# A change to a kernel

A Trainium2 kernel in raw Bass. Each change is traced through the code before it is run; then its result is given, and at the end why.

## The inputs

The reference program's inputs, by name, type and shape:

~~~text
x: float32 [32, 256, 256]
ctx_1024: float32 [32, 256, 256]
g_xattn: float32 [1]
g_ffn: float32 [1]
L0_xattn_Wq: float32 [256, 1024]
L0_xattn_Wkv: float32 [256, 2048]
L0_xattn_Wout: float32 [1024, 256]
L0_xattn_bout: float32 [256]
L0_ffn_ln1_g: float32 [256]
L0_ffn_ln1_b: float32 [256]
L0_ffn_w1: float32 [1024, 256]
L0_ffn_b1: float32 [1024]
L0_ffn_ln2_g: float32 [1024]
L0_ffn_ln2_b: float32 [1024]
L0_ffn_w2: float32 [256, 1024]
L0_ffn_b2: float32 [256]
~~~

## The kernel

This version passes the check below. Parts that the changes do not touch are left out, as marked.

~~~python
from contextlib import ExitStack
import concourse.bass as bass
from concourse import mybir
F32 = mybir.dt.float32
BF16 = mybir.dt.bfloat16
ALU = mybir.AluOpType
ACT = mybir.ActivationFunctionType
AX = mybir.AxisListType
P = 128
D = 256
H = 1024
KD = D // P
KH = H // P
T = 4
TOKENS = 32 * 256
S = TOKENS // (P * T)
LN_EPS = 1e-5
QEPS = 1e-5
QMAX = 127.0
ROUND = 1.5 * 2.0 ** 23
# ... lines 21 to 23 left out
def wait(engine, sem, value):
    if isinstance(value, int) and value <= 0:
        return
    engine.wait_ge(sem, value)
class Step:
    def __init__(self, i, u):
        self.i, self.u = i, u
        self.own = u
# ... lines 32 to 41 stand in the diff
    c_v = ctx_in.rearrange("b n d -> (b n) d").rearrange("(s p t) d -> s p (t d)", p=P, t=T)
    o_v = out.rearrange("b n d -> (b n) d").rearrange("(s p t) d -> s p (t d)", p=P, t=T)
    parts_dram = nc.dram_tensor("split_vectors", (4, NPROD, H), BF16, kind="Internal").ap()
    stack = ExitStack()
    with stack:
        def sb(name, shape, dt=F32):
            return stack.enter_context(nc.sbuf_tensor(name, shape, dt))
        def sem(name):
            return stack.enter_context(nc.semaphore(name))
        ident_f = sb("ident_f", [P, P])
        ident_b = sb("ident_b", [P, P], BF16)
        ones_f = sb("ones_f", [P, P])
        ones_b = sb("ones_b", [P, P], BF16)
        half_neg = sb("half_neg", [P, T])
        wvo = sb("wvo", [P, KD, D])
        w1T = sb("w1T", [P, KD, H], BF16)
        w2T = sb("w2T", [P, KH, D], BF16)
# ... lines 59 to 61 left out
        tg = sb("tg", [P, 2])
        deq1 = sb("deq1", [P, 1])
        deq1_inv = sb("deq1_inv", [P, 1])
        deq2 = sb("deq2", [P, 1])
        g1_bc = sb("g1_bc", [P, D])
        bl1_bc = sb("bl1_bc", [P, D])
        g2_bc = sb("g2_bc", [P, H])
        b2_bc = sb("b2_bc", [P, D])
# ... lines 70 to 72 left out
        bout_rows = sb("bout_rows", [P, D], BF16)
        b1_rows = sb("b1_rows", [P, T, H], BF16)
        ln2_rows = sb("ln2_rows", [P, T, H], BF16)
        x_in = sb("x_in", [P, 2, T * D])
        c_in = sb("c_in", [P, 2, T * D])
        ctxT = sb("ctxT", [P, T * KD * P])
        x1 = sb("x1", [P, 2, T, D])
        x1b = sb("x1b", [P, 2, T, D])
        res = sb("res", [P, 2, T, D])
        h1 = sb("h1", [P, T, D])
        q1 = sb("q1", [P, T, D])
        q1T = sb("q1T", [P, T * KD * P], BF16)
# ... lines 85 to 100 left out
        rstd2 = sb("rstd2", [P, 2, T])
# ... lines 102 to 104 left out
        rows = sb("rows", [P, P], BF16)
        amax2 = sb("amax2", [P, T])
        amax2_g = sb("amax2_g", [P, T])
        amax2_inv = sb("amax2_inv", [P, T])
        s2 = sb("s2", [P, T])
        d2 = sb("d2", [P, T])
        def lend(buffer, half, blocks):
            return buffer[:, 2 * half:2 * half + 2, :].rearrange("p t n -> p (t n)") \
                .rearrange("p (k n) -> p k n", k=blocks)
# ... lines 114 to 122 stand in the diff
        parts_out, rows_in, bout_in = sem("parts_out"), sem("rows_in"), sem("bout_in")
        consts, rows_zero, vec_zero = sem("consts"), sem("rows_zero"), sem("vec_zero")
        wv_turned, wv_copied = sem("wv_turned"), sem("wv_copied")
        wvo_done, wvo_copied = sem("wvo_done"), sem("wvo_copied")
        tanh_done = sem("tanh_done")
        prep = sem("prep")
        split_done = sem("split_done")
        wabs_done, wsum_done = sem("wabs_done"), sem("wsum_done")
        wround_done, wT_done, wT_copied = sem("wround_done"), sem("wT_done"), sem("wT_copied")
        wfactors = sem("wfactors")
        x_loaded = [sem("x_loaded0"), sem("x_loaded1")]
        c_loaded = [sem("c_loaded0"), sem("c_loaded1")]
        stored = [sem("stored0"), sem("stored1")]
        ctxT_done, ctxT_copied = sem("ctxT_done"), sem("ctxT_copied")
        attn_done, x1_done = sem("attn_done"), sem("x1_done")
# ... lines 138 to 140 left out
        q1_steps, q1_done = sem("q1_steps"), sem("q1_done")
        q1T_done, q1T_copied = sem("q1T_done"), sem("q1T_copied")
        hid_done, gelu_done = sem("hid_done"), sem("gelu_done")
        square_done, var2_done = sem("square_done"), sem("var2_done")
        rstd2_done, dev2_done = sem("rstd2_done"), sem("dev2_done")
        gain2_done, x1b_done = sem("gain2_done"), sem("x1b_done")
        corr_done, y_done, amax2_done = sem("corr_done"), sem("y_done"), sem("amax2_done")
        q2_steps, q2_done = sem("q2_steps"), sem("q2_done")
        q2T_done, q2T_copied = sem("q2T_done"), sem("q2T_copied")
        ffn_done, final_done = sem("ffn_done"), sem("final_done")
        split_steps = sem("split_steps")
        rows_done, rows_copied = sem("rows_done"), sem("rows_copied")
        def steps(engine, body):
            for step in range(-2, 4):
                body(Step(step // 2, step % 2), step)
            with engine.Fori(2, S // 2 - 1) as i:
                body(Step(i, 0))
                body(Step(i, 1))
            for step in range(S - 2, S + 2):
                body(Step(step // 2, step % 2), step)
        block = stack.enter_context(nc.Block())
# ... lines 162 to 171 stand in the diff
                wait(sp, final_done, finished)
                sp.dma_start(o_v[m].squeeze(0) if half else o_v[m],
                             res[:, parity, :, :].rearrange("p t d -> p (t d)")) \
                    .then_inc(stored[parity], 16)
            sp.dma_start(wv_raw[:, :, :], Wkv[:, H:2 * H].rearrange("(k p) n -> p k n", p=P)) \
                .then_inc(wv_in, 16)
            load(0, False, 0, 0)
            sp.dma_start(w1_raw[:, :, :], w1.rearrange("(k p) n -> p k n", p=P)).then_inc(w1_in, 16)
            sp.dma_start(w2_raw[:, :, :], w2.rearrange("(k p) n -> p k n", p=P)).then_inc(w2_in, 16)
# ... lines 181 to 183 left out
            with sp.Fori(0, S // 2 - 3) as j:
# ... lines 185 to 187 left out
            load(S - 1, False, 1, S - 2)
            for m in range(S - 6, S):
                store(m, False, m % 2, T * (m + 1))
            for parity in (0, 1):
                sp.wait_ge(stored[parity], 16 * (S // 2))
        @block.gpsimd
        def _(pool):
            nc.gpsimd.memset(ident_f[:, :], 0.0).then_inc(consts, 1)
# ... lines 196 to 198 left out
            nc.gpsimd.affine_select(out=ident_f[:, :], in_=ident_f[:, :], compare_op=ALU.not_equal,
# ... lines 200 to 202 left out
            nc.gpsimd.tensor_copy(ident_b[:, :], ident_f[:, :]).then_inc(consts, 1)
            nc.gpsimd.memset(ones_b[:, :], 1.0).then_inc(consts, 1)
            nc.gpsimd.memset(bout_rows[:, :], 0.0).then_inc(rows_zero, 1)
# ... lines 206 to 212 left out
            def body(st, step=None):
                def gain(t):
                    wait(pool, q2T_done, st.count(T, -1))
                    wait(pool, gelu_done, st.count(T, 0, t + 1))
                    nc.gpsimd.tensor_tensor(y[:, st.own, t, :], u[:, t, :], g2_bc[:, :],
                                            ALU.mult).then_inc(gain2_done, 1)
                def gain_and_bias():
                    wait(pool, n1_done, st.count(1, 1, 1))
                    nc.gpsimd.tensor_tensor(
                        h1[:, :, :], h1[:, :, :], g1_bc[:, :].unsqueeze(1).to_broadcast([P, T, D]),
                        ALU.mult).then_inc(h1_gain, 1)
                    wait(pool, h1_gain, st.count(1, 1, 1))
                    nc.gpsimd.tensor_tensor(
                        h1[:, :, :], h1[:, :, :], bl1_bc[:, :].unsqueeze(1).to_broadcast([P, T, D]),
# ... lines 227 to 253 stand in the diff
            act.dma_start(tg[:, 0:1], g_x.rearrange("(a n) -> a n", a=1).to_broadcast([P, 1])) \
                .then_inc(gates_in, 16)
            act.dma_start(tg[:, 1:2], g_f.rearrange("(a n) -> a n", a=1).to_broadcast([P, 1])) \
                .then_inc(gates_in, 16)
            act.wait_ge(vec_zero, 1)
            for n, v in enumerate((b1, ln2_g, ln2_b, bout)):
                act.dma_start(vec[n:n + 1, 0:v.shape[0]], v.rearrange("(a n) -> a n", a=1)) \
# ... lines 261 to 267 left out
            nc.scalar.activation(tg[:, :], tg[:, :], ACT.Tanh).then_inc(tanh_done, 1)
# ... lines 269 to 272 left out
            for n, slot in enumerate((slot_a, slot_b)):
                act.wait_ge(wv_turned, n + 1)
                nc.scalar.copy(wvT[:, 4 * n:4 * n + 4, :].rearrange("p k d -> p (k d)"), slot[:, :]) \
# ... lines 276 to 278 left out
            act.dma_start(bout_rows[0:NPART, :], parts_dram[3, 0:NPART, 0:D]).then_inc(bout_in, 16)
# ... lines 280 to 285 left out
            nc.scalar.copy(wvo[:, :, :].rearrange("p k d -> p (k d)"), slot_c[:, 0:KD * D]) \
                .then_inc(wvo_copied, 1)
            def weight_copies(w, dst):
                for n, slot in enumerate((slot_a, slot_b)):
                    act.wait_ge(wT_done, 2 * w + n + 1)
                    nc.scalar.activation(dst[n], slot[:, :], ACT.Copy, bias=-ROUND) \
                        .then_inc(wT_copied, 1)
            def body(st, step=None):
                def gelu(t):
                    wait(act, hid_done, st.count(T, 0, t + 1))
# ... lines 296 to 298 left out
                    nc.scalar.activation(u[:, t, :], (slot_b, slot_a)[t % 2][:, :], ACT.Gelu,
                                         scale=d1[:, t:t + 1], accum_out=usum[:, t:t + 1]) \
                        .then_inc(gelu_done, 1)
                def square(t):
                    wait(act, gelu_done, st.count(T, 0, t + 1))
                    wait(act, square_done, st.count(T, 0, t - 1) if t else st.count(T, 0))
                    nc.scalar.activation(junk[:, t % 2, :], u[:, t, :], ACT.Square, scale=-float(H),
# ... lines 306 to 312 stand in the diff
                    wait(act, q2T_done, st.count(T, -1, t + 1))
# ... lines 314 to 340 stand in the diff
                if st.has(-1):
# ... lines 342 to 357 stand in the diff
            dve.wait_ge(vec_in, 64)
            nc.vector.tensor_copy(vec_parts[:, 0, :], vec[:, :]).then_inc(prep, 1)
            dve.wait_ge(prep, 1)
            nc.vector.tensor_tensor(vec_rest[:, :], vec[:, :], vec_parts[:, 0, :], ALU.subtract) \
                .then_inc(prep, 1)
            dve.wait_ge(prep, 2)
            nc.vector.tensor_copy(vec_parts[:, 1, :], vec_rest[:, :]).then_inc(prep, 1)
# ... lines 365 to 371 left out
            nc.vector.tensor_scalar(b2_bc[:, :], b2_bc[:, :], tg[:, 1:2], None, ALU.mult) \
                .then_inc(wfactors, 1)
            def prepare_weights(w):
# ... lines 375 to 377 left out
                nc.vector.tensor_reduce(wsum[:, w:w + 1], raw, AX.X, ALU.add,
                                        apply_absolute_value=True).then_inc(wabs_done, 1)
                dve.wait_ge(wsum_done, w + 1)
                nc.vector.tensor_scalar(wmean[:, w:w + 1], slot_c[:, 512 * w:512 * w + 1],
                                        1.0 / (D * H), QEPS, ALU.mult, ALU.max).then_inc(prep, 1)
                dve.wait_ge(prep, base + 1)
                nc.vector.reciprocal(wscale[:, w:w + 1], wmean[:, w:w + 1]).then_inc(prep, 1)
                dve.wait_ge(prep, base + 2)
                nc.vector.tensor_scalar(raw, raw, wscale[:, w:w + 1], ROUND, ALU.mult, ALU.add) \
                    .then_inc(prep, 1)
                dve.wait_ge(prep, base + 3)
                nc.vector.tensor_scalar(raw, raw, ROUND + 1.0, ROUND - 1.0, ALU.min, ALU.max) \
                    .then_inc(wround_done, 1)
                if w == 0:
                    nc.vector.tensor_scalar(deq1_inv[:, :], wscale[:, 0:1], QMAX, None, ALU.mult)
                    nc.vector.tensor_scalar(deq1[:, :], wmean[:, 0:1], 1.0 / QMAX, None, ALU.mult) \
                        .then_inc(prep, 1)
                else:
                    nc.vector.tensor_scalar(deq2[:, :], wmean[:, 1:2], tg[:, 1:2], 1.0 / QMAX,
                                            ALU.mult, ALU.mult).then_inc(wfactors, 1)
            def body(st, step=None):
# ... lines 399 to 409 stand in the diff
                            parts_q[:, :, :, 3 * (n // 2):3 * (n // 2) + 3],
                            value[:, :, :].unsqueeze(3).to_broadcast(shape))
                    else:
                        value = (stat, rest)[n // 2]
                        op = nc.vector.tensor_tensor(rest[:, :, :], value[:, :, :],
                                                     parts_q[:, :, :, 3 * (n // 2)], ALU.subtract)
                    op.then_inc(split_steps, 1)
                def normalise(t):
                    if t == 0:
                        wait(dve, rstd1_done, st.count(1, 1, 1))
                    op = nc.vector.tensor_scalar(h1[:, t, :], x1[:, st.other, t, :],
                                                 mean1[:, t:t + 1], rstd1[:, t:t + 1],
                                                 ALU.subtract, ALU.mult)
                    if t == T - 1:
                        op.then_inc(n1_done, 1)
                def ln2_row(t):
# ... lines 426 to 457 stand in the diff
                def join_statistics(n):
                    wait(dve, norm_steps, st.count(4, 2, n + 1))
                    if n == 0:
                        nc.vector.tensor_tensor(mean1[:, :], bn[:, :, 1], bn[:, :, 4], ALU.add)
                        nc.vector.tensor_tensor(gap1[:, :], bn[:, :, 1], bn[:, :, 4], ALU.subtract)
                        nc.vector.tensor_tensor(var1[:, :], bn[:, :, 2], bn[:, :, 5], ALU.add) \
                            .then_inc(norm_steps, 1)
                    elif n == 1:
                        nc.vector.tensor_scalar(mean1[:, :], mean1[:, :], 0.5, None, ALU.mult)
                        nc.vector.tensor_tensor(gap1[:, :], gap1[:, :], gap1[:, :], ALU.mult) \
                            .then_inc(norm_steps, 1)
                    elif n == 2:
                        nc.vector.scalar_tensor_tensor(
                            out=var1[:, :], in0=gap1[:, :], scalar=D / 4.0, in1=var1[:, :],
                            op0=ALU.mult, op1=ALU.add).then_inc(norm_steps, 1)
                    else:
# ... lines 474 to 499 stand in the diff
                        wait(dve, h1_done, st.count(1, 1, 1))
                        nc.vector.tensor_reduce(amax1[:, :], h1[:, :, :], AX.X, ALU.max,
                                                apply_absolute_value=True).then_inc(q1_steps, 1)
                    elif n == 1:
                        wait(dve, q1_steps, st.count(4, 1, 1))
                        nc.vector.tensor_scalar(amax1[:, :], amax1[:, :], QEPS, None, ALU.max) \
                            .then_inc(q1_steps, 1)
                    elif n == 2:
                        wait(dve, q1_steps, st.count(4, 1, 2))
# ... lines 509 to 515 stand in the diff
                        nc.vector.tensor_scalar(d1[:, :], amax1[:, :], deq1[:, 0:1], None,
                                                ALU.mult).then_inc(q1_steps, 1)
# ... lines 518 to 531 stand in the diff
                def deviation():
                    wait(dve, rstd2_done, st.count(1, 0, 1))
                    nc.vector.tensor_tensor(stat[:, :, 1], var2[:, :], rstd2[:, st.own, :],
                                            ALU.mult).then_inc(dev2_done, 1)
                if step == -1:
                    prepare_weights(0)
                    dve.wait_ge(prep, 8)
                if step == 0:
                    prepare_weights(1)
# ... lines 541 to 572 stand in the diff
                    variance()
                for n in range(4):
                    if st.has(2):
# ... lines 576 to 586 stand in the diff
            pe.wait_ge(consts, 8)
            pe.wait_ge(wv_in, 16)
            for n, slot in enumerate((slot_a, slot_b)):
                for m in range(4):
                    for k in range(KD):
                        turned = nc.tensor.transpose(
                            slot[:, m * D + k * P:m * D + (k + 1) * P],
                            wv_raw[:, k, (4 * n + m) * P:(4 * n + m + 1) * P], ident_f[:, :])
                turned.then_inc(wv_turned, 1)
            pe.wait_ge(wout_in, 16)
            pe.wait_ge(wv_copied, 2)
            for k in range(KD):
                for m in range(KH):
                    product = nc.tensor.matmul(slot_c[:, k * D:(k + 1) * D],
                                               wvT[:, m, k * P:(k + 1) * P], wout_raw[:, m, :],
                                               start=(m == 0), stop=(m == KH - 1))
            product.then_inc(wvo_done, 1)
            def turn_weights(w, blocks):
                pe.wait_ge(wabs_done, w + 1)
                pe.wait_ge(wvo_copied, 1)
                nc.tensor.matmul(slot_c[:, 512 * w:512 * w + 1], ones_f[:, :], wsum[:, w:w + 1],
                                 start=True, stop=True).then_inc(wsum_done, 1)
                pe.wait_ge(wround_done, w + 1)
                for n, slot in enumerate((slot_a, slot_b)):
                    if w == 1:
                        pe.wait_ge(wT_copied, n + 1)
                    for j in range(8):
                        turned = nc.tensor.transpose(slot[:, j * P:(j + 1) * P], blocks(n, j),
# ... lines 615 to 666 stand in the diff
                        half = slice(512 * n, 512 * (n + 1))
                        nc.tensor.matmul(slot[:, half], rows[:, :], b1_rows[:, t, half],
                                         start=True, stop=False)
                        for k in range(KD):
                            product = nc.tensor.matmul(
                                slot[:, half], q1T[:, (t * KD + k) * P:(t * KD + k + 1) * P],
                                w1T[:, k, half], start=False, stop=(k == KD - 1))
                    product.then_inc(hid_done, 1)
# ... lines 675 to 681 stand in the diff
                    for k in range(KH):
                        turned = nc.tensor.transpose(slot[:, k * P:(k + 1) * P],
                                                     y[:, st.other, t, k * P:(k + 1) * P],
                                                     ident_f[:, :])
# ... lines 686 to 754 stand in the diff
        'L0_ffn_w2', 'L0_ffn_b2']
def kernel(**inputs):
    import numpy as _np
    import concourse.bacc as _bacc
    from concourse import mybir as _mybir
    from concourse.bass_utils import run_bass_kernel_spmd as _run
    nc = _bacc.Bacc("TRN2", target_bir_lowering=False, num_devices=1)
# ... lines 762 to 772 left out
~~~

## The check

Each version is built for the chip and then run in the instruction-level simulator with its race detector on. The run must end, and the outputs must be finite and agree with the reference within bounds. A version can fail by a data race, a semaphore race, a deadlock, NaN or inf, wrong values, a read of memory that it has not written, or a refusal by the build. The simulator fills memory that was never written with NaN and refuses most reads of bytes that still belong to an earlier tile.

## Change 1, to the kernel above

~~~diff
--- before.py
+++ after.py
@@ -32,10 +32,12 @@
         self.other = 1 - u
     def has(self, d):
         return not isinstance(self.i, int) or 0 <= 2 * self.i + self.u + d < S
-    def count(self, per, d, extra=0):
-        return self.i * (2 * per) + (per * (self.u + d) + extra)
+    def count(self, per, d, extra=0, most=S):
+        n = self.i * (2 * per) + (per * (self.u + d) + extra)
+        return min(n, per * most) if isinstance(n, int) else n
     def pairs(self, d):
-        return self.i * 16 + 16 * (d // 2 + 1)
+        return min(16 * (self.i + d // 2 + 1), 8 * S) if isinstance(self.i, int) \
+            else self.i * 16 + 16 * (d // 2 + 1)
 def block_kernel(nc, x, ctx_in, g_x, g_f, Wkv, Wout, bout, ln1_g, ln1_b, w1, b1, ln2_g, ln2_b, w2, b2,
                  out):
     x_v = x.rearrange("b n d -> (b n) d").rearrange("(s p t) d -> s p (t d)", p=P, t=T)
@@ -114,9 +116,10 @@
         wv_raw, wout_raw = lend(u, 0, KD), lend(u, 1, KH)
         w1_raw, w2_raw = lend(y[:, 1, :, :], 0, KH), lend(y[:, 1, :, :], 1, KD)
         wvT = lend(y[:, 0, :, :], 0, KH)
-        slot_a, slot_b, slot_c, slot_q = [
-            stack.enter_context(nc.psum_tensor(n, [P, 1024], F32))
-            for n in ("slot_a", "slot_b", "slot_c", "slot_q")]
+        slot_a, slot_b, slot_c = [stack.enter_context(nc.psum_tensor(n, [P, 1024], F32))
+                                  for n in ("slot_a", "slot_b", "slot_c")]
+        bank_q = stack.enter_context(nc.psum_tensor("bank_q", [P, 512], F32))
+        bank_f = stack.enter_context(nc.psum_tensor("bank_f", [P, 512], F32))
         parts_q = parts[:, :, 0:3 * NPROD].rearrange("p t (q j) -> p t q j", q=3)
         wv_in, wout_in, w1_in, w2_in = sem("wv_in"), sem("wout_in"), sem("w1_in"), sem("w2_in")
         gates_in, vec_in, bc_in = sem("gates_in"), sem("vec_in"), sem("bc_in")
@@ -162,10 +165,10 @@
         @block.sync
         def _(sp):
             def load(m, half, parity, released):
-                wait(sp, ctxT_done, released)
+                wait(sp, ctxT_done, released * 2)
                 sp.dma_start(c_in[:, parity, :], c_v[m].squeeze(0) if half else c_v[m]) \
                     .then_inc(c_loaded[parity], 16)
-                wait(sp, x1_done, released)
+                wait(sp, x1_done, released * 2)
                 sp.dma_start(x_in[:, parity, :], x_v[m].squeeze(0) if half else x_v[m]) \
                     .then_inc(x_loaded[parity], 16)
             def store(m, half, parity, finished):
@@ -227,27 +230,29 @@
                         ALU.add).then_inc(h1_done, 1)
                 def residual_and_bias():
                     wait(pool, wfactors, 1)
-                    wait(pool, x1_done, st.count(1, 0, 1))
+                    wait(pool, x1_done, st.count(2, 0, 2))
                     wait(pool, final_done, st.count(T, -1))
                     nc.gpsimd.tensor_tensor(
                         x1b[:, st.own, :, :], x1[:, st.own, :, :],
                         b2_bc[:, :].unsqueeze(1).to_broadcast([P, T, D]), ALU.add) \
                         .then_inc(x1b_done, 1)
+                if st.has(0):
+                    residual_and_bias()
                 if st.has(1):
                     gain_and_bias()
                 if st.has(0):
                     gain(0)
-                    residual_and_bias()
                     gain(1)
-                    gain(2)
                     wait(pool, var2_done, st.count(1, 0, 1))
                     nc.gpsimd.tensor_tensor(rstd2[:, st.own, :], var2[:, :], half_neg[:, :],
                                             ALU.pow).then_inc(rstd2_done, 1)
-                    gain(3)
+                    gain(2)
                 if st.has(2):
                     wait(pool, var1_done, st.count(1, 2, 1))
                     nc.gpsimd.tensor_tensor(rstd1[:, :], var1[:, :], half_neg[:, :], ALU.pow) \
                         .then_inc(rstd1_done, 1)
+                if st.has(0):
+                    gain(3)
             steps(pool, body)
         @block.scalar
         def _(act):
@@ -306,7 +311,7 @@
                                          bias=usum[:, t:t + 1], accum_out=usq[:, t:t + 1]) \
                         .then_inc(square_done, 1)
                 def quantise(t):
-                    wait(act, q2_steps, st.count(5, -1, 5))
+                    wait(act, q2_steps, st.count(10, -1, 5 * (t // 2) + 5))
                     nc.scalar.activation(y[:, st.other, t, :], y[:, st.other, t, :], ACT.Copy,
                                          scale=s2[:, t:t + 1], bias=ROUND).then_inc(q2_done, 1)
                 def take_turned(t):
@@ -314,27 +319,33 @@
                     wait(act, ffn_done, st.count(T, -1, max(t - 1, 0)))
                     nc.scalar.activation(q2T[:, t % 2, :], (slot_b, slot_a)[t % 2][:, :],
                                          ACT.Copy, bias=-ROUND).then_inc(q2T_copied, 1)
+                def take_context(h):
+                    half = slice(512 * h, 512 * (h + 1))
+                    wait(act, ctxT_done, st.count(2, 2, h + 1))
+                    wait(act, attn_done, st.count(2, 1, h + 1))
+                    nc.scalar.copy(ctxT[:, half], bank_q[:, :]).then_inc(ctxT_copied, 1)
+                def take_first(h):
+                    half = slice(512 * h, 512 * (h + 1))
+                    wait(act, q1T_done, st.count(2, 1, h + 1))
+                    wait(act, hid_done, st.count(T, 0, 2 * h + 2))
+                    nc.scalar.activation(q1T[:, half], bank_q[:, :], ACT.Copy, bias=-ROUND) \
+                        .then_inc(q1T_copied, 1)
                 if st.has(2):
-                    wait(act, ctxT_done, st.count(1, 2, 1))
-                    wait(act, attn_done, st.count(1, 2))
-                    nc.scalar.copy(ctxT[:, :], slot_q[:, :]).then_inc(ctxT_copied, 1)
+                    take_context(0)
                 if step == -1:
                     weight_copies(0, [w1T[:, k, :] for k in range(KD)])
                 if step == 0:
                     weight_copies(1, [w2T[:, 4 * n:4 * n + 4, :].rearrange("p k d -> p (k d)")
                                       for n in range(2)])
-                if st.has(0) or st.has(-1):
-                    wait(act, rows_done, st.count(1, 0, 1))
-                    wait(act, corr_done, st.count(T, -1))
-                    wait(act, hid_done, st.count(T, 0))
-                    nc.scalar.copy(rows[:, :], slot_b[:, 0:P // 2].bitcast(BF16)) \
-                        .then_inc(rows_copied, 1)
                 if st.has(0):
                     gelu(0)
                     gelu(1)
                     square(0)
                     gelu(2)
                     square(1)
+                if st.has(2):
+                    take_context(1)
+                if st.has(0):
                     gelu(3)
                     square(2)
                     square(3)
@@ -342,16 +353,20 @@
                     quantise(0)
                     quantise(1)
                     take_turned(0)
+                    take_turned(1)
                     quantise(2)
-                    take_turned(1)
                     quantise(3)
                     take_turned(2)
                     take_turned(3)
                 if st.has(1):
-                    wait(act, q1T_done, st.count(1, 1, 1))
-                    wait(act, hid_done, st.count(T, 1) if st.has(0) else 0)
-                    nc.scalar.activation(q1T[:, :], slot_q[:, :], ACT.Copy, bias=-ROUND) \
-                        .then_inc(q1T_copied, 1)
+                    take_first(0)
+                    take_first(1)
+                if st.has(1) or st.has(0):
+                    wait(act, rows_done, st.count(1, 1, 1, S + 1))
+                    wait(act, corr_done, st.count(T, 0))
+                    wait(act, hid_done, st.count(T, 1))
+                    nc.scalar.copy(rows[:, :], slot_b[:, 0:P // 2].bitcast(BF16)) \
+                        .then_inc(rows_copied, 1)
             steps(act, body)
         @block.vector
         def _(dve):
@@ -399,11 +414,11 @@
                 def split(n):
                     shape = [P, T, 3, NPART]
                     if n == 0:
-                        wait(dve, dev2_done, st.count(1, 0))
-                        wait(dve, q1_steps, st.count(4, 0, 4) if st.has(0) else 0)
-                        wait(dve, rows_done, st.count(1, 0))
+                        wait(dve, dev2_done, st.count(1, 1))
+                        wait(dve, q1_steps, st.count(4, 1, 4))
+                        wait(dve, rows_done, st.count(1, 1, 0, S + 1))
                     else:
-                        wait(dve, split_steps, st.count(5, 0, n))
+                        wait(dve, split_steps, st.count(5, 1, n, S + 1))
                     if n % 2 == 0:
                         value = (stat, rest, rest)[n // 2]
                         op = nc.vector.tensor_copy(
@@ -426,32 +441,37 @@
                     row = y[:, st.other, t, :]
                     wait(dve, corr_done, st.count(T, -1, t + 1))
                     wait(dve, gain2_done, st.count(T, -1, t + 1))
-                    nc.vector.tensor_tensor(row, row, (slot_c if t else slot_a)[:, :], ALU.add) \
+                    nc.vector.tensor_tensor(row, row, slot_c[:, :], ALU.add) \
                         .then_inc(y_done, 1)
                 def ln2_max(t):
                     wait(dve, y_done, st.count(T, -1, t + 1))
                     nc.vector.tensor_reduce(amax2[:, t:t + 1], y[:, st.other, t, :], AX.X, ALU.max,
                                             apply_absolute_value=True).then_inc(amax2_done, 1)
-                def final(pair):
-                    wait(dve, ffn_done, st.count(T, -2, 2 * pair + 2))
-                    wait(dve, x1b_done, st.count(1, -2, 1))
-                    wait(dve, stored[st.own], st.pairs(-4))
+                def final(d, pair):
+                    parity = st.own if d == -2 else st.other
+                    wait(dve, ffn_done, st.count(T, d, 2 * pair + 2))
+                    if pair == 0:
+                        wait(dve, x1b_done, st.count(1, d, 1))
+                        wait(dve, stored[parity],
+                             st.pairs(-4) if d == -2 else st.pairs(-2 if st.u else -4))
                     for t in (2 * pair, 2 * pair + 1):
                         nc.vector.scalar_tensor_tensor(
-                            out=res[:, st.own, t, :], in0=slot_c[:, D * t:D * (t + 1)],
-                            scalar=d2[:, t:t + 1], in1=x1b[:, st.own, t, :], op0=ALU.mult,
+                            out=res[:, parity, t, :], in0=bank_f[:, D * (t % 2):D * (t % 2 + 1)],
+                            scalar=d2[:, t:t + 1], in1=x1b[:, parity, t, :], op0=ALU.mult,
                             op1=ALU.add).then_inc(final_done, 1)
-                def residual():
-                    wait(dve, attn_done, st.count(1, 2, 1))
-                    wait(dve, x_loaded[st.own], st.pairs(2))
-                    wait(dve, x1b_done, st.count(1, 0, 1) if st.has(0) else 0)
+                def residual(h):
+                    wait(dve, attn_done, st.count(2, 2, h + 1))
+                    if h == 0:
+                        wait(dve, x_loaded[st.own], st.pairs(2))
+                        wait(dve, x1b_done, st.count(1, 0, 1))
                     nc.vector.scalar_tensor_tensor(
-                        out=x1[:, st.own, :, :].rearrange("p t d -> p (t d)"), in0=slot_q[:, :],
-                        scalar=tg[:, 0:1], in1=x_in[:, st.own, :], op0=ALU.mult, op1=ALU.add) \
+                        out=x1[:, st.own, 2 * h:2 * h + 2, :].rearrange("p t d -> p (t d)"),
+                        in0=bank_q[:, :], scalar=tg[:, 0:1],
+                        in1=x_in[:, st.own, 512 * h:512 * (h + 1)], op0=ALU.mult, op1=ALU.add) \
                         .then_inc(x1_done, 1)
                 def statistics(t):
-                    if t == 0:
-                        wait(dve, x1_done, st.count(1, 2, 1))
+                    if t % 2 == 0:
+                        wait(dve, x1_done, st.count(2, 2, t // 2 + 1))
                     op = nc.vector.bn_stats(bn[:, t, :], x1[:, st.own, t, :])
                     if t == T - 1:
                         op.then_inc(norm_steps, 1)
@@ -474,26 +494,29 @@
                         nc.vector.tensor_scalar(var1[:, :], var1[:, :], (1.0 + LN_EPS) / D,
                                                 LN_EPS * LN_EPS, ALU.mult, ALU.add) \
                             .then_inc(var1_done, 1)
-                def second_scales(n):
+                def second_scales(pair, n):
+                    two = slice(2 * pair, 2 * pair + 2)
                     if n == 0:
-                        wait(dve, amax2_done, st.count(T, -1, T))
+                        wait(dve, amax2_done, st.count(T, -1, 2 * pair + 2))
                         wait(dve, rstd2_done, st.count(1, -1, 1))
-                        nc.vector.tensor_tensor(amax2_g[:, :], amax2[:, :], rstd2[:, st.other, :],
-                                                ALU.mult).then_inc(q2_steps, 1)
+                        nc.vector.tensor_tensor(amax2_g[:, two], amax2[:, two],
+                                                rstd2[:, st.other, two], ALU.mult) \
+                            .then_inc(q2_steps, 1)
                     elif n == 1:
-                        wait(dve, q2_steps, st.count(5, -1, 1))
-                        nc.vector.tensor_scalar(amax2_g[:, :], amax2_g[:, :], QEPS, None, ALU.max) \
+                        wait(dve, q2_steps, st.count(10, -1, 5 * pair + 1))
+                        nc.vector.tensor_scalar(amax2_g[:, two], amax2_g[:, two], QEPS, None,
+                                                ALU.max).then_inc(q2_steps, 1)
+                    elif n == 2:
+                        wait(dve, q2_steps, st.count(10, -1, 5 * pair + 2))
+                        nc.vector.reciprocal(amax2_inv[:, two], amax2_g[:, two]) \
                             .then_inc(q2_steps, 1)
-                    elif n == 2:
-                        wait(dve, q2_steps, st.count(5, -1, 2))
-                        nc.vector.reciprocal(amax2_inv[:, :], amax2_g[:, :]).then_inc(q2_steps, 1)
-                        nc.vector.tensor_scalar(d2[:, :], amax2_g[:, :], deq2[:, 0:1], None,
+                        nc.vector.tensor_scalar(d2[:, two], amax2_g[:, two], deq2[:, 0:1], None,
                                                 ALU.mult).then_inc(q2_steps, 1)
                     else:
-                        wait(dve, q2_steps, st.count(5, -1, 4))
+                        wait(dve, q2_steps, st.count(10, -1, 5 * pair + 4))
                         nc.vector.scalar_tensor_tensor(
-                            out=s2[:, :], in0=amax2_inv[:, :], scalar=QMAX,
-                            in1=rstd2[:, st.other, :], op0=ALU.mult, op1=ALU.mult) \
+                            out=s2[:, two], in0=amax2_inv[:, two], scalar=QMAX,
+                            in1=rstd2[:, st.other, two], op0=ALU.mult, op1=ALU.mult) \
                             .then_inc(q2_steps, 1)
                 def first_scales(n):
                     if n == 0:
@@ -509,7 +532,7 @@
                         nc.vector.reciprocal(amax1_inv[:, :], amax1[:, :]).then_inc(q1_steps, 1)
                     else:
                         wait(dve, q1_steps, st.count(4, 1, 3))
-                        wait(dve, gelu_done, st.count(T, 1) if st.has(0) else 0)
+                        wait(dve, gelu_done, st.count(T, 1))
                         nc.vector.tensor_scalar(s1[:, :], amax1_inv[:, :], QMAX, None, ALU.mult)
                         nc.vector.tensor_scalar(stat[:, :, 2], amax1_inv[:, :], deq1_inv[:, 0:1],
                                                 None, ALU.mult)
@@ -518,14 +541,14 @@
                 def quantise(t):
                     if t == 0:
                         wait(dve, q1_steps, st.count(4, 1, 4))
-                        wait(dve, q1T_done, st.count(1, 1))
+                        wait(dve, q1T_done, st.count(2, 1))
                     op = nc.vector.tensor_scalar(q1[:, t, :], h1[:, t, :], s1[:, t:t + 1],
                                                  ROUND, ALU.mult, ALU.add)
-                    if t == T - 1:
+                    if t % 2 == 1:
                         op.then_inc(q1_done, 1)
                 def variance():
                     wait(dve, square_done, st.count(T, 0, T))
-                    wait(dve, split_steps, st.count(5, 0, 5))
+                    wait(dve, split_steps, st.count(5, 0, 5, S + 1))
                     nc.vector.tensor_scalar(stat[:, :, 0], usum[:, :], -1.0 / H, None, ALU.mult)
                     nc.vector.tensor_scalar(var2[:, :], usq[:, :], 1.0 / float(H) ** 3, LN_EPS,
                                             ALU.mult, ALU.add).then_inc(var2_done, 1)
@@ -541,32 +564,37 @@
                     dve.wait_ge(wfactors, 2)
                 if step == -2:
                     dve.wait_ge(tanh_done, 1)
-                if st.has(0) or st.has(-1):
-                    for n in range(5):
-                        split(n)
                 if st.has(1):
                     for t in range(T):
                         normalise(t)
                 if st.has(-1):
                     ln2_row(0)
                 if st.has(-2):
-                    final(0)
-                    final(1)
+                    final(-2, 1)
                 if st.has(-1):
                     ln2_max(0)
-                    for t in range(1, T):
-                        ln2_row(t)
-                        if t < T - 1:
-                            ln2_max(t)
+                    ln2_row(1)
+                    ln2_max(1)
                 if st.has(2):
-                    residual()
-                if st.has(-1):
-                    ln2_max(T - 1)
-                for n in range(T):
+                    residual(0)
+                for n in range(4):
                     if st.has(-1):
-                        second_scales(n)
-                    if st.has(2):
+                        second_scales(0, n)
+                    if st.has(2) and n < 2:
                         statistics(n)
+                if st.has(-1):
+                    ln2_row(2)
+                    ln2_max(2)
+                    ln2_row(3)
+                if st.has(2):
+                    residual(1)
+                if st.has(-1):
+                    ln2_max(3)
+                for n in range(4):
+                    if st.has(-1):
+                        second_scales(1, n)
+                    if st.has(2) and n < 2:
+                        statistics(n + 2)
                 if st.has(1):
                     first_scales(0)
                 if st.has(0):
@@ -576,11 +604,16 @@
                         join_statistics(n)
                     if st.has(1) and n > 0:
                         first_scales(n)
+                if st.has(-1):
+                    final(-1, 0)
                 if st.has(1):
                     for t in range(T):
                         quantise(t)
                 if st.has(0):
                     deviation()
+                if st.has(1) or st.has(0):
+                    for n in range(5):
+                        split(n)
             steps(dve, body)
         @block.tensor
         def _(pe):
@@ -615,52 +648,53 @@
                                                      ident_f[:, :])
                     turned.then_inc(wT_done, 1)
             def body(st, step=None):
-                def turn_context():
-                    wait(pe, c_loaded[st.own], st.pairs(2))
-                    wait(pe, q1T_copied, st.count(1, 1))
-                    wait(pe, x1_done, st.count(1, 2))
-                    for b in range(T * KD):
-                        turned = nc.tensor.transpose(slot_q[:, b * P:(b + 1) * P],
-                                                     c_in[:, st.own, b * P:(b + 1) * P],
+                def turn_context(h):
+                    if h == 0:
+                        wait(pe, c_loaded[st.own], st.pairs(2))
+                        wait(pe, q1T_copied, st.count(2, 1))
+                        wait(pe, x1_done, st.count(2, 2))
+                    else:
+                        wait(pe, x1_done, st.count(2, 2, 1))
+                    for b in range(T * KD // 2):
+                        c = h * T * KD // 2 + b
+                        turned = nc.tensor.transpose(bank_q[:, b * P:(b + 1) * P],
+                                                     c_in[:, st.own, c * P:(c + 1) * P],
                                                      ident_f[:, :])
                     turned.then_inc(ctxT_done, 1)
-                def attention(t):
-                    if t == 0:
-                        wait(pe, ctxT_copied, st.count(1, 2, 1))
-                    acc = slot_q[:, t * D:(t + 1) * D]
-                    nc.tensor.matmul(acc, ones_b[:, :], bout_rows[:, :], start=True, stop=False)
-                    for k in range(KD):
-                        b = t * KD + k
-                        product = nc.tensor.matmul(acc, ctxT[:, b * P:(b + 1) * P], wvo[:, k, :],
-                                                   start=False, stop=(k == KD - 1))
-                    if t == T - 1:
-                        product.then_inc(attn_done, 1)
+                def attention(h):
+                    wait(pe, ctxT_copied, st.count(2, 2, h + 1))
+                    for t in (2 * h, 2 * h + 1):
+                        acc = bank_q[:, (t % 2) * D:(t % 2 + 1) * D]
+                        nc.tensor.matmul(acc, ones_b[:, :], bout_rows[:, :], start=True, stop=False)
+                        for k in range(KD):
+                            b = t * KD + k
+                            product = nc.tensor.matmul(acc, ctxT[:, b * P:(b + 1) * P],
+                                                       wvo[:, k, :], start=False,
+                                                       stop=(k == KD - 1))
+                    product.then_inc(attn_done, 1)
                 def turn_statistics():
-                    wait(pe, q2T_copied, st.count(T, -1))
-                    wait(pe, split_steps, st.count(5, 0, 5))
+                    wait(pe, q2T_copied, st.count(T, -1, 3))
+                    wait(pe, gelu_done, st.count(T, 0, 3))
+                    wait(pe, split_steps, st.count(5, 1, 5, S + 1))
                     nc.tensor.transpose(slot_b[:, 0:P // 2].bitcast(BF16),
                                         parts[:, :, :].rearrange("p t r -> p (t r)"),
                                         ident_b[:, :]).then_inc(rows_done, 1)
-                def correction(t):
-                    slot = slot_c if t else slot_a
-                    if t == 0:
-                        wait(pe, rows_copied, st.count(1, 0, 1))
-                    elif t == 1:
-                        wait(pe, final_done, st.count(T, -1))
-                    else:
-                        wait(pe, y_done, st.count(T, -1, t))
+                def correction(d, t):
+                    wait(pe, rows_copied, st.count(1, d + 1, 1, S + 1))
+                    wait(pe, y_done, st.count(T, d, t))
                     for n in range(2):
-                        terms = nc.tensor.matmul(slot[:, 512 * n:512 * (n + 1)], rows[:, :],
+                        terms = nc.tensor.matmul(slot_c[:, 512 * n:512 * (n + 1)], rows[:, :],
                                                  ln2_rows[:, t, 512 * n:512 * (n + 1)],
                                                  start=True, stop=True)
                     terms.then_inc(corr_done, 1)
                 def hidden(t):
                     slot = (slot_b, slot_a)[t % 2]
+                    if t % 2 == 0:
+                        wait(pe, q1T_copied, st.count(2, 0, t // 2 + 1))
                     if t == 0:
-                        wait(pe, q1T_copied, st.count(1, 0, 1))
-                        wait(pe, rows_copied, st.count(1, 0, 1))
+                        wait(pe, rows_copied, st.count(1, 0, 1, S + 1))
                     elif t == 1:
-                        wait(pe, y_done, st.count(T, -1, 1) if st.has(-1) else 0)
+                        wait(pe, q2T_copied, st.count(T, -1))
                     else:
                         wait(pe, gelu_done, st.count(T, 0, t - 1))
                     for n in range(2):
@@ -675,7 +709,7 @@
                 def turn_second(t):
                     slot = (slot_b, slot_a)[t % 2]
                     if t < 2:
-                        wait(pe, gelu_done, st.count(T, 0, t + 3) if st.has(0) else 0)
+                        wait(pe, gelu_done, st.count(T, 0, t + 3))
                     else:
                         wait(pe, q2T_copied, st.count(T, -1, t - 1))
                     wait(pe, q2_done, st.count(T, -1, t + 1))
@@ -686,69 +720,76 @@
                     turned.then_inc(q2T_done, 1)
                 def second_product(t):
                     wait(pe, q2T_copied, st.count(T, -1, t + 1))
-                    wait(pe, y_done, st.count(T, -1, T))
+                    if t % 2 == 0:
+                        wait(pe, final_done, st.count(T, -1, t))
                     for k in range(KH):
-                        product = nc.tensor.matmul(slot_c[:, t * D:(t + 1) * D],
+                        product = nc.tensor.matmul(bank_f[:, (t % 2) * D:(t % 2 + 1) * D],
                                                    q2T[:, t % 2, k * P:(k + 1) * P], w2T[:, k, :],
                                                    start=(k == 0), stop=(k == KH - 1))
                     product.then_inc(ffn_done, 1)
-                def turn_first():
-                    wait(pe, q1_done, st.count(1, 1, 1))
-                    wait(pe, x1_done, st.count(1, 2, 1) if st.has(2) else 0)
-                    for b in range(T * KD):
+                def turn_first(h):
+                    wait(pe, q1_done, st.count(2, 1, h + 1))
+                    if h == 0:
+                        wait(pe, x1_done, st.count(2, 3))
+                    else:
+                        wait(pe, q1T_copied, st.count(2, 1, 1))
+                    for b in range(T * KD // 2):
+                        c = h * T * KD // 2 + b
                         turned = nc.tensor.transpose(
-                            slot_q[:, b * P:(b + 1) * P],
-                            q1[:, b // KD, (b % KD) * P:(b % KD + 1) * P], ident_f[:, :])
+                            bank_q[:, b * P:(b + 1) * P],
+                            q1[:, c // KD, (c % KD) * P:(c % KD + 1) * P], ident_f[:, :])
                     turned.then_inc(q1T_done, 1)
                 if st.has(2):
-                    turn_context()
+                    turn_context(0)
                 if step == -2:
                     pe.wait_ge(wvo_copied, 1)
                     pe.wait_ge(bout_in, 16)
                 if step == -1:
                     turn_weights(0, lambda n, j: w1_raw[:, j, n * P:(n + 1) * P])
                 if step == 0:
+                    pe.wait_ge(rows_copied, 1)
                     turn_weights(1, lambda n, j: w2_raw[:, j % KD, (4 * n + j // KD) * P:
                                                         (4 * n + j // KD + 1) * P])
                     pe.wait_ge(wT_copied, 4)
                     pe.wait_ge(rows_in, 16 * 2 * T)
-                if st.has(0) or st.has(-1):
-                    turn_statistics()
-                if st.has(-1):
-                    correction(0)
                 if st.has(0):
                     hidden(0)
+                    hidden(1)
                 if st.has(2):
                     attention(0)
-                if st.has(0):
-                    hidden(1)
+                if st.has(-1):
+                    correction(-1, 1)
+                if st.has(0):
+                    hidden(2)
+                if st.has(2):
+                    turn_context(1)
+                if st.has(-1):
+                    correction(-1, 2)
+                if st.has(0):
+                    hidden(3)
                 if st.has(2):
                     attention(1)
                 if st.has(-1):
-                    correction(1)
-                if st.has(0):
-                    hidden(2)
-                if st.has(2):
-                    attention(2)
-                if st.has(-1):
-                    correction(2)
-                if st.has(0):
-                    hidden(3)
-                if st.has(-1):
-                    correction(3)
-                if st.has(2):
-                    attention(3)
-                if st.has(-1):
+                    correction(-1, 3)
                     turn_second(0)
                     turn_second(1)
                     second_product(0)
+                    second_product(1)
                     turn_second(2)
-                    second_product(1)
                     turn_second(3)
+                if st.has(1):
+                    turn_first(0)
+                    turn_first(1)
+                if st.has(-1):
                     second_product(2)
+                if st.has(1) or st.has(0):
+                    if step == -1:
+                        pe.wait_ge(wT_copied, 2)
+                    turn_statistics()
+                if st.has(0):
+                    correction(0, 0)
+                if st.has(-1):
                     second_product(3)
-                if st.has(1):
-                    turn_first()
             steps(pe, body)
 _INS = ['x', 'ctx_1024', 'g_xattn', 'g_ffn', 'L0_xattn_Wkv', 'L0_xattn_Wout', 'L0_xattn_bout',
         'L0_ffn_ln1_g', 'L0_ffn_ln1_b', 'L0_ffn_w1', 'L0_ffn_b1', 'L0_ffn_ln2_g', 'L0_ffn_ln2_b',
~~~

### Trace

1. Hunks in order.
 - `count` gains a cap `per * most`; `pairs` gains a cap `8 * S`, with S = 8192/512 = 16.
 - PSUM: `slot_q` (2 banks) becomes `bank_q` and `bank_f`, one bank each; total 6+2 = 8 banks, as before.
 - SP `load`: waits on `ctxT_done` and `x1_done` doubled.
 - Pool: `residual_and_bias` first, `gain(3)` last.
 - ACT: halved `take_context`/`take_first`, reordered quantise, `rows` copy moved to the end.
 - DVE: `split` moved a step earlier to the tail; `final` split over two steps; halved residual, scales and quantise.
 - PE: halved context, attention and first turn; `correction` on `slot_c` only, with `correction(0,0)` at the tail; `second_product` into `bank_f`.

2. Counts. Per-step numbers: g = 2i+u. In the Python steps, i is an int and the cap applies; in the Fori, i runs from 2 to 6, g = 4..13, and the cap is skipped. With d at most 3, `count(2,3)` at g=13 gives 32 = 2*16, equal to the cap. `count(1,2,1)` gives 16. The loop therefore never needs the cap.
 `st.has` inside the loop returns True; d=-2 gives 2..11 and d=2 gives 6..15, all valid.

3. `pairs`. c_loaded with d=2: 16*(i+2); for tile g+2 of parity u the number of same-parity tiles is i+2. Correct. For d = -2 the code gives `pairs(-4)` = 16*(i-1) stores for tile g-2, which is same-parity index i-1, so all i-1 earlier stores; `final(-2,1)`, being pair 1, does not make this wait. Correct. `final(-1,0)`: tile g-1, parity `other`. For u=1 the tile is 2i, index i, needing i stores: `pairs(-2)` = 16*i. For u=0 the tile is 2i-1, index i-1, needing 16*(i-1): `pairs(-4)`. Correct. Only pair 0 waits; pair 1 of that tile follows on DVE one step later, after the same store wait.

4. SP. `load(..., released)` doubles its number. `load(S - 1, False, 1, S - 2)`: tile 15 reuses the buffer of tile 13, so 14 tiles must be done; released = 14, doubled to 28. The loop calls are left out; the expression `released * 2` works on an int or a register expression. `c_in` is read by `turn_context`, whose second increment comes from the last transpose of half 1. PE completes matmuls in order, so 28 covers tile 13. Closed.

5. Startup, g=-2 (tile 0 context). PE: `turn_context(0)` waits c_loaded 16, `q1T_copied` count(2,1) = 2*(-1) = -2, skipped; x1_done 0. `bank_q` is written and ctxT_done=1. ACT `take_context(0)` waits 1 and attn_done count(2,1,1) = -1, skipped. PE next waits `wvo_copied` and `bout_in`, then `attention(0)` (ctxT_copied 1) overwrites `bank_q` after the copy. DVE `residual(0)` waits attn 1, then x1_done=1. `turn_context(1)` waits x1_done 1. ACT `take_context(1)`: ctxT_done 2, attn_done count(2,1,2)=0. `attention(1)` waits ctxT_copied 2; `residual(1)` waits attn 2.
 In attention both t columns share a bank, `start=True` on each; the first group is closed before the second opens, so the cleared bits matter to nothing. At has(1): tile -1, absent. Nothing else runs. x1b_done count(1,0,1) = -1, skipped.

6. g=-1 (tile 1 context, tile 0 first quantisation). PE: `turn_context(0)` needs q1T_copied count(2,1)=0 and x1_done count(2,2)=2. Then `turn_weights(0)` uses slots a, b, c. Then attention(0), turn_context(1), attention(1).
 DVE at -1: `prepare_weights(0)`, wait prep 8, normalise tile 0 (rstd1 from g=-2), `residual(0)`. Does the DVE wait in `prepare_weights` for `wsum_done`, which PE gives only after `turn_context(0)`? From DVE that one needs only x1_done 2, from step -2. No cycle.
 Then first_scales, quantise: q1_done 1, 2. PE `turn_first(0)`: q1_done count(2,1,1)=1, x1_done count(2,3)=2*2=4, met by both residuals of tile 1. ACT `take_first(0)` waits q1T_done 1 and hid_done count(4,0,2) = -2. PE turn_first(1) waits q1T_copied 1. Good.

7. Tail at g=-1: `split(0..4)`. n=0 waits dev2_done count(1,1)=0, q1_steps count(4,1,4)=4, rows_done count(1,1)=0. It reads `stat`: column 2 from first_scales(3), columns 0 and 1 belong to tile -1, with nothing written by this body. Is `stat` initialised? The memory zeroing lines are left out. The before code split at g=0, also before any `variance` or `deviation` had run for a tile, so the same columns were read; any memset of `stat` on Pool must precede that. The new split comes after `first_scales(0)`, which waits h1_done, a Pool increment from inside `body`, after all Pool preparation was issued. The Trainium skill warns that Pool instructions do not synchronise across cores, but h1_done rests on each core working through its own share in order, so it covers earlier Pool work. If the memset is on DVE instead, its wait is unseen.

8. `turn_statistics` at g=-1 waits wT_copied 2, split_steps count(5,1,5)=5; q2T_copied and gelu negative. It writes `slot_b`, free after weight copy 0. ACT's final copy waits rows_done 1 and sets rows_copied 1. At g=0 PE waits rows_copied 1 before `turn_weights(1)`, protecting `slot_b`.
 ACT at g=0 runs `take_context(0)` then `weight_copies(1)`, before gelu; PE does turn_context(0), turn_weights(1), hidden(0). DVE `prepare_weights(1)` precedes any wait on them. `w2_raw` lies in y parity 1. Pool at g=0 writes y[:,0]. `wvT` there was consumed by `wvo_done`, preceding w1T. Closed.

9. g=0 through the cross-engine order. PE `hidden(0)`: q1T_copied 1, rows_copied 1, writes slot_b. hidden(1): q1T_copied covered? It uses t=1, q1T columns 256..511, half 0: yes. slot_a: `q2T_copied` count(4,-1) = -4; weight copies waited by wT_copied 4. hidden(2): q1T_copied 2, gelu 1. `attention(0)` waits ctxT_copied; ACT issued that before gelu. `turn_context(1)` waits x1_done from DVE residual(0). ACT after gelu(2), square(1) takes context 1, needing ctxT_done; then gelu(3). PE hidden(3) needs gelu 2. No cycle.

10. Steady step, g=5 (tile 4 second part, tile 6 first product, tile 7 context).
 PE: turn_context(0) needs q1T_copied 2*6=12, x1_done 14. hidden(0) of tile 5 writes `slot_b`, needs q1T_copied 11 and rows_copied 6. Rows copy g=4 is number 6 (first at -1), reached at the end of ACT g=4, which was after all four q2T copies of tile 3. hidden(1) into slot_a needs q2T_copied 16: tiles 0..3 complete. attention(0); correction(-1,1): rows_copied count(1,0,1)=6, y_done 17.
 `rows` hazard: correction(-1,1..3) at g=5 reads the rows copied at g=4, number 6. Those rows must carry tile 4's ln2 statistics and tile 5's b1 term. split at g=4 ran after tile 4's `variance`, `deviation` and tile 5's scales. hidden of tile 5 uses the same. Both match. The next `rows` copy at g=5 waits corr_done count(4,0)=20 (tiles 0..4) and hid_done count(4,1)=24 (tiles 0..5). Good.

11. correction(0,0) at the tail of g=4 writes `slot_c` for tile 4: waits y_done count(4,0,0)=16, so the previous readers are done. `ln2_row(0)` at g=5 waits corr_done 17 and gain2_done 17. Pool gain(0) at g=4 gave it. y parity: g=4 writes own; g=5 reads other. Good. correction(-1,1) waits y_done 17, so row 0 was consumed.

12. `gain(t)` of g=5 writes y[:,1], waiting q2T_done count(4,-1)=16, tile 3 turned. Good. Pool order: residual_and_bias at g=5 writes x1b[own] for tile 5, waiting final_done count(4,-1)=16, meaning tiles 0..3 fully final. Tile 3's pair 1 final is DVE `final(-2,1)` at g=5, early; it waits ffn_done count(4,-2,4)=16. DVE before it runs normalise at g=5 (waits rstd1_done count(1,1,1)=7) and ln2_row(0) (gain2_done 17, corr_done 17). rstd1_done 7 was issued by Pool at g=4, before gain(3). None depends on Pool g=5. But `gain_and_bias` now follows residual_and_bias: h1 only needed at first_scales, later than final. No cycle.

13. d2 and bank_f. second_product(0,1) of tile 4 at g=5: final_done count(4,-1,0)=16. second_product(2) waits final_done 18, produced by DVE `final(-1,0)` at g=5. PE reaches second_product(2) after turn_first(0,1), needing q1_done from `quantise`, which DVE issues after final(-1,0). final(-1,0) needs ffn_done 18 from products 0,1: before. Good. `d2` pair 1 for tile 4 is written at g=5 by second_scales(1,2); last read by final(-2,1) of tile 3, earlier on the same DVE. At g=6 `final(-2,1)` precedes second_scales(1). second_scales(0) of tile 5 overwrites columns 0,1, read by final(-1,0) at g=5 earlier. Its q2_steps ordering: readers of d2 waited? d2 pair 0 columns are read after x1b and ffn_done, ffn following q2T, q2_done and q2_steps count(10,-1,5). Pair 1's product follows q2_steps 10. Good.

14. turn_second at g=5: turn_second(0) into slot_b needs gelu_done count(4,0,3)=23, (1) slot_a 24; ACT square reads `u`, not slots. turn_second(2) into slot_b needs q2T_copied 17, (3) 18. ACT: take_turned(0), take_turned(1), quantise(2), quantise(3), take(2). take_turned(1) waits q2T_done 18 and ffn_done count(4,-1,0)=16. turn_second(1) needs q2_done 18, given. take(2) writes q2T[0], waits ffn_done 17. take(3) waits 18. Closed. PE second_product(2) waits q2T_copied 19; ACT take(2) precedes take_first. Good. PE places turn_statistics before second_product(3): it writes slot_b, waiting q2T_copied count(4,-1,3)=19, slot_b's last reader t=2. split at g=5 waits dev2 and q1_steps, DVE after quantise; quantise needs no product 3. Good.

15. `bank_q` cycle: `turn_first(0)` waits x1_done count(2,3)=16 at g=5, tile 7 half 1 read. take_first(0) waits hid_done count(4,0,2)=22; half 0 of q1T was read by hidden 0,1 of tile 5. turn_first(1) waits q1T_copied 13. Good. ctxT half 0 overwrite waits attn_done count(2,1,1): at g=5 13, tile 6 half 0. Good. `quantise` of q1 waits q1T_done count(2,1)=12.
 split readers: turn_statistics reads `parts`, guarded by rows_done count(1,1)=6 at g=5: number 6 was g=4's. `stat` column 2 written by first_scales(3) at g=5 after split g=4 reads; that read completes? first_scales waits gelu_done count(4,1)=24, where hidden of tile 5 follows rows, hence split. `variance` waits split_steps count(5,0,5)=30: six splits. Good. `deviation` writes stat column 1 after rstd2_done, after var2. split(0) reads column 0 after dev2_done 6. Good.

16. End, g=15: has(1) false, has(0) true. split(0): q1_steps min(68,64)=64; rows_done count(1,1,0,17)=16, and 16 splits ran. split_steps 85 cap 85. turn_statistics, rows copy 17 with cap 17; hid_done cap 64, corr_done 60. correction(0,0): rows_copied 17. g=16: correction(-1,t) rows_copied count(1,0,1,17)=17. first half finals of tile 15: final(-1,0), u=0, `pairs(-4)`=16*7; PE second_product(2) waits final_done 62. turn_second: gelu capped 64. second_scales(1) normal. g=17: final(-2,1) ffn 64. x1b of tile 15: `pair==0` waited x1b_done 16. g=14 turn_first x1_done count(2,3) = 34 capped at 32. g=14 `residual` absent. first_scales' gelu_done count(4,1) = 60 at g=14. All closed.

17. Residual race: x1b reads x1[own] at g=5, tile 5; `residual(0)` overwrites x1[own] with tile 7 after x1b_done 6; Pool gives it after final_done 16, which DVE already issued. Also normalise of tile 5 had read x1[1] earlier: its completion precedes h1_done and x1b? Normalise at g=4 fed n1_done, q1, hidden, ahead. `statistics` by halves uses x1_done 2g+5 and 2g+6, and `bn` was last read by join_statistics of the prior step, followed by its var1_done and rstd1. Closed. `final(-1,0)` reads x1b[other], overwritten by Pool only after final_done 20. Closed.

18. Weighing: no fault found. The riskiest new access is the early `turn_statistics` into `slot_b`, closed by `wait(pe, q2T_copied, st.count(T, -1, 3))` and `wait(pe, gelu_done, st.count(T, 0, 3))`. What remains open is the initialisation of `stat` in unprinted lines. The forecast is a pass.

Verdict before the run: it passes the check (chance of passing: 80 in 100).

### Result

The version passed the check.

## Why change 1 passed

A near version failed with a data race:

~~~text
PsumBankConflict: PSUM bank conflict (core 0): PE WRITE(slot_b) and the earlier Activation READ(slot_b) both use PSUM bank 2, partitions 0-31, and nothing orders them: the earlier instruction is Activation instruction #36 and engine PE is only synchronized with Activation instructions through #35.
Prior Instruction I-445 : ACT TensorCopy wait:S[rows_done]>=1 out=[dt.bfloat16@rows_set:[[128, 128], [1, 128]]] in=[dt.bfloat16@slot_b_set:[[2048, 128], [1, 128]]]  update:S[rows_copied]++1
[cut]
~~~

From that version to this one:

~~~diff
--- before.py
+++ after.py
@@ -748,4 +748,5 @@
                     turn_weights(0, lambda n, j: w1_raw[:, j, n * P:(n + 1) * P])
                 if step == 0:
+                    pe.wait_ge(rows_copied, 1)
                     turn_weights(1, lambda n, j: w2_raw[:, j % KD, (4 * n + j // KD) * P:
                                                         (4 * n + j // KD + 1) * P])
@@ -783,4 +784,6 @@
                     second_product(2)
                 if st.has(1) or st.has(0):
+                    if step == -1:
+                        pe.wait_ge(wT_copied, 2)
                     turn_statistics()
                 if st.has(0):
~~~

The change moves `split`, `turn_statistics` and the `rows` copy to the end of the previous step. The first statistics transpose therefore writes `slot_b` at step -1, and ACT reads it back in `nc.scalar.copy(rows[:, :], slot_b[:, 0:P // 2].bitcast(BF16))`. At step 0 PE writes `slot_b` again, in `turn_weights(1)`.

Inside `turn_weights(1)`, `wT_copied` at 2 shows only that the first weight copies are finished. At step 0 `turn_context(0)` waits `q1T_copied` 2, set by `take_first(1)`, the ACT compute instruction just before the rows copy. So only `pe.wait_ge(rows_copied, 1)` orders that copy before the second weights.

The near version lacks that line. It also lacks `pe.wait_ge(wT_copied, 2)`, which guards an earlier ACT read of `slot_b`, the first weight copy, and not the read in the message. Its message names an ACT TensorCopy out of `slot_b` that sets `rows_copied`, and says PE is synchronized only through #35 while the copy is #36. The PE instruction is cut; in the printed code the next PE write to `slot_b` after that copy is the `turn_weights(1)` transpose.

The deciding rule is in the message and in the PSUM page of the Trainium skill: two engines' accesses to one bank and quadrant must be ordered. Later steps are held by `turn_statistics` waits and by `hidden(0)`, which waits `rows_copied`; step 16 has no `hidden(0)`, and there `correction(-1, 1)` waits `rows_copied` before `turn_second(0)`.

On a chip. No chip run of this version is shown, and a pass in the simulator leaves that open.

The trace in hindsight. The forecast was right. Step 8 decided it: it found the `rows_copied` wait before `turn_weights(1)` and said it protects `slot_b`; the near version shows exactly that. Step 18 instead named the steady-state waits of `turn_statistics` as the riskiest place, which are sound but are not what the near version lacked.

Step 10 is false in "tile 6 first product": at g=5 `hidden` multiplies tile 5, as the same step says later, while tile 6 is quantised and turned. Step 5 is false in "Nothing else runs": at g=-2 `statistics` and `join_statistics` on DVE and the `rstd1` power on Pool also run for tile 0, and step 6 relies on that `rstd1`.

Step 7 rested on left-out lines for the first contents of `stat`; the pass settles that doubt for the simulator.

To carry over. When a PSUM read moves to the end of an earlier pipeline step, check the setup code that runs once between the steps: each write there by another engine into that bank and quadrant must be ordered after the moved read, here by a wait on that read's own semaphore, since a semaphore set by the instruction before it is one short.
